# A change to a kernel

A Trainium2 kernel in raw Bass. Each change is traced through the code before it is run; then its result is given, and at the end why.

## The inputs

From the reference program:

~~~python
kernel_name = 'mk_gnn_ffn_d1_gnn_r8_0d09bc'
_drawn_inputs = setup_inputs
def setup_inputs(seed: int=0):
    np.random.seed(seed)
    _w = jnp.asarray
    def _rec_inputs():
        import jax
        import jax.numpy as jnp
        _gk = jax.random.key(seed)
        x = -0.000125 + 0.9999 * jax.random.normal(jax.random.fold_in(_gk, 1), (8192, 512), jnp.float32)
        src = jax.random.randint(jax.random.fold_in(_gk, 2), (131072,), 0, 8192, jnp.int32)
        dst = jax.random.randint(jax.random.fold_in(_gk, 3), (131072,), 0, 8192, jnp.int32)
        _o = jnp.argsort(dst, stable=True)
        src = src[_o]
        dst = dst[_o]
        edge_weight = jax.random.uniform(jax.random.fold_in(_gk, 12), (131072,), jnp.float32, 0.0, 0.999998)
        return (x, src, dst, edge_weight)
    x, src, dst, edge_weight = _rec_inputs()
    def _L0_gnn_setup():
        import jax, jax.numpy as jnp
        import numpy as np
        N_NODES = 8192
        N_EDGES = 65536
        FEAT_DIM = 512
        EMBED_DIM = 512
        key = jax.random.key(seed)
        k1, k2, k3, k4, k5 = jax.random.split(key, 5)
        x = jax.random.normal(k1, (N_NODES, FEAT_DIM), dtype=jnp.float32)
        limit = float(np.sqrt(6.0 / (EMBED_DIM + FEAT_DIM)))
        weight = jax.random.uniform(k2, (EMBED_DIM, FEAT_DIM), dtype=jnp.float32, minval=-limit, maxval=limit)
        row = jax.random.randint(k3, (N_EDGES,), 0, N_NODES, dtype=jnp.int64)
        col = jax.random.randint(k4, (N_EDGES,), 0, N_NODES, dtype=jnp.int64)
        vals = jax.random.uniform(k5, (N_EDGES,), dtype=jnp.float32)
        return {'x': x, 'weight': weight, 'row': row, 'col': col, 'vals': vals}
    _L0_gnn_all = _L0_gnn_setup()
    _L0_gnn_in = {k: v for k, v in _L0_gnn_all.items() if k in ('weight',)}
    del _L0_gnn_all
    def _L0_ffn_setup():
        import jax, jax.numpy as jnp
        import numpy as np
        MARK_AX = 0
        OP_MUL = 1
        OPCODE_BASE = 2
        ALU_LO, ALU_HI = (64, 80)
        AX_CARRY_LO, AX_CARRY_HI = (96, 112)
        OUTPUT_LO, OUTPUT_HI = (128, 144)
        NIB_A, NIB_B, RESULT, OP_START = (0, 1, 2, 3)
        GE_DIM = 160
        N_POS = 8
        N_LAYERS = 7
        OPCODE = 27
        def _decode_nibble(x16):
            return jnp.argmax(x16 > 0.5, axis=-1).astype(x16.dtype)
        key = jax.random.key(seed)
        k1, k2, k3 = jax.random.split(key, 3)
        x_bd = jax.random.uniform(k1, (4, 1024, 512), dtype=jnp.float32)
        W = jax.random.normal(k2, (N_LAYERS, GE_DIM, GE_DIM), dtype=jnp.float32) * 0.05
        b = jax.random.normal(k3, (N_LAYERS, GE_DIM), dtype=jnp.float32) * 0.01
        return {'x_bd': x_bd, 'W': W, 'b': b}
    _L0_ffn_all = _L0_ffn_setup()
    _L0_ffn_in = {k: v for k, v in _L0_ffn_all.items() if k in ('W', 'b')}
    del _L0_ffn_all
    return {'x': x, 'src': src, 'dst': dst, 'edge_weight': edge_weight, 'L0_gnn_weight': _L0_gnn_in['weight'], 'L0_ffn_W': _L0_ffn_in['W'], 'L0_ffn_b': _L0_ffn_in['b']}
def setup_inputs(seed=0):
    import zlib
    import numpy as np
    out = dict(_drawn_inputs(seed))
    spreads = {}
    factors = {}
    for name, (base, spread) in spreads.items():
        noise = np.random.default_rng([zlib.crc32(name.encode()), seed]).standard_normal(out[name].shape)
        drawn = base * np.exp(spread * noise) if base else spread * noise
        out[name] = jnp.asarray(drawn.astype(out[name].dtype))
    for name, factor in factors.items():
        out[name] = (out[name] * factor).astype(out[name].dtype)
    return out
~~~

## The kernel

This version passes the check below. Parts that the changes do not touch are left out, as marked.

~~~python
from contextlib import ExitStack
from itertools import chain, islice
import concourse.bass as bass
from concourse import mybir
F32 = mybir.dt.float32
I32 = mybir.dt.int32
I16 = mybir.dt.int16
BF16 = mybir.dt.bfloat16
ALU = mybir.AluOpType
ACT = mybir.ActivationFunctionType
AX_X = mybir.AxisListType.X
def gnn_ffn(nc, x, src, dst, edge_weight, gnn_w, ffn_w, ffn_b, out):
    P = 128
    N, D = x.shape
    E = src.shape[0]
    T = N // P
    KD = D // P
    PARTS = 4
    NC = E // (P * PARTS)
    NS = NC + T - 1
    NSP = NC + T
    AHEAD = 8
    MORE = 2 * AHEAD
# ... lines 24 to 36 stand in the diff
    GH = G // 2
    GP = 96
    LH = L - 2
    NT = 4
# ... lines 41 to 46 left out
    GS = 216
# ... lines 48 to 54 left out
    def sort_slots():
# ... lines 56 to 75 left out
        yield "source", 0, 0
        for what in ("maxima", "counts", "rows"):
            yield what + " summed", 0, 0
            for _ in range(TURN_SLOTS):
                yield "rest", 0, 0
            yield what, 0, 0
    TURNS = 2 * (QB - 7) - 1
    SORT_SLOTS = list(sort_slots())
# ... lines 84 to 92 stand in the diff
        for g in range(2):
            for at, (what, _, _) in enumerate(SORT_SLOTS):
                if g and vector > end - 12.0 and not is_open:
                    head = at
# ... lines 97 to 106 left out
                vector += vector_times.get(what, 0.0)
                inverts.append(0)
                while b < LOADS and (vector > start + (b * LT + 1) * tile or what in ON_TENSOR and b <= n // LT):
                    inverts[-1], b = inverts[-1] + 1, b + 1
        inverts[-1] += LOADS - b
# ... lines 112 to 125 stand in the diff
        def sb(name, shape, dt=F32):
            return ctx.enter_context(nc.sbuf_tensor(name, shape, dt))
        def sem(name):
            return ctx.enter_context(nc.semaphore(name))
        h_dram = nc.dram_tensor("h_rows", [N, D], F32, kind="Internal").ap()
        x1 = sb("x1", [P, T, D])
        EARLY = 2 * LH * 2 * GP + 4 * GP + 4 * 2 * GS
        AT_S = RING * D
        AT_EARLY = AT_S + SR * P
# ... lines 135 to 141 stand in the diff
            at = [start]
            def carve(n, dt=F32):
                at[0] += n
                assert at[0] <= end, (at[0], end)
                v = region[:, at[0] - n:at[0]]
                return v if dt == F32 else v.bitcast(dt)
            return carve
        carve = carver(0, AT_IOTA)
        w_load = carve(KD * D).rearrange("p (k f) -> p k f", k=KD)
# ... lines 151 to 156 left out
        carve = carver(AT_EARLY, AT_IOTA)
        all_fwT = carve(2 * LH * 2 * GP)[0:GP, :]
        fwT = all_fwT.rearrange("p (h l e) -> p h l e", h=2, l=LH)
        all_fw_in = carve(4 * GP)[0:GP, :]
# ... lines 161 to 163 left out
        iota_n = region[:, AT_IOTA:AT_DATA].bitcast(I16)
        carve = carver(AT_DATA, AT_SORT)
        dst_i = [carve(NC, I32) for _ in range(PARTS)]
        src_f = [carve(NC) for _ in range(PARTS)]
# ... lines 168 to 177 stand in the diff
        chunk_end = carve(NC).bitcast(I32)
        tile_end = carve(T).bitcast(I32)
        carve = carver(0, AT_EARLY)
# ... lines 181 to 200 left out
        carve = carver(AT_IOTA, AT_DATA)
        wide = max(SLOTS + P, PASSES * GS)
        both = carve(wide)
# ... lines 204 to 214 left out
        ident = sb("ident", [P, P])
        before = sb("before", [P, P])
# ... lines 217 to 225 left out
        w_sum = sb("w_sum", [P, 2 * KD])
# ... lines 227 to 235 left out
        bias = sb("bias", [GP, 2, L - 1])
        fw_out = sb("fw_out", [GP, 2])
        b_out = sb("b_out", [1, 1])
        psum = ctx.enter_context(nc.psum_tensor("psum", [P, 8 * D], F32))
        banks = psum[:, 0:AGG * D].rearrange("p (t f) -> p t f", t=AGG)
        def bank(i, n=1):
            return psum[:, i * D:(i + n) * D]
        XT_BANK, LOW_BANK, KEY_BANK, WEIGHT_BANK = 4, 4, 6, 7
        turned_keys = bank(KEY_BANK)[:, 0:NC]
        turned_weights = bank(WEIGHT_BANK)[:, 0:NC]
        counted = bank(WEIGHT_BANK)[:, NC:NC + T + 1]
        s_w = sem("w_loaded")
        s_edge = [[sem(f"{what}_loaded{g}") for what in ("src", "dst", "weight")] for g in range(PARTS)]
        s_x = [sem(f"x_loaded{i}") for i in range(LOADS)]
        s_const = sem("constants")
        s_v = sem("vector_steps")
        s_sort = [sem(f"sort_steps{g}") for g in range(PARTS)]
        s_turn_k = [sem(f"keys_turned_psum{g}") for g in range(PARTS)]
        s_turn_w = [sem(f"weights_turned_psum{g}") for g in range(PARTS)]
        s_key_in = [sem(f"keys_turned{g}") for g in range(PARTS)]
        s_wgt_in = [sem(f"weights_turned{g}") for g in range(PARTS)]
        s_index = sem("parts_indexed")
        s_fin = [sem(f"staircase_steps{g}") for g in range(PARTS)]
        s_stair = [sem(f"staircase_sums{g}") for g in range(PARTS)]
        s_tab = sem("parts_tabled")
        s_sum, s_wmean, s_wc = sem("row_sums"), sem("w_means"), sem("w_centred")
        s_wtr, s_wev = sem("w_transposed"), sem("w_evacuated")
# ... lines 263 to 265 left out
        s_hst = [sem(f"h_stored{u}") for u in range(4)]
        s_gat = [sem(f"rows_gathered{k}") for k in range(RING)]
# ... lines 268 to 275 left out
        s_fz = sem("ffn_in_cleared")
# ... lines 277 to 300 left out
        def counters(eng, *names):
            found = [ctx.enter_context(eng.register(name)) for name in names]
# ... lines 303 to 308 left out
        def ranges(g, i):
            first, last = max(0, i - NC + 1), min(T - 1, i)
            return ({"min_val": g * T + 1 + first, "max_val": g * T + 1 + last},
                    {"min_val": g * NC + 1 + i - last, "max_val": g * NC + 1 + i - first})
        def not_below_zero(eng, loaded, wanted):
            for of, to in zip(loaded, wanted):
# ... lines 315 to 321 stand in the diff
                if what == "turn":
                    if turns == turn:
                        break
                    turns += 1
                steps += SORT_STEPS.get(what, 0)
                buffer ^= what == "weights"
# ... lines 328 to 340 left out
        def _(sp):
            def load_edges(g):
                for to, given, done_by in zip((src_f[g].bitcast(I32), dst_i[g], weight[g]), (src, dst, edge_weight), s_edge[g]):
                    sp.dma_start(to, given.rearrange("(g p t) -> g p t", g=PARTS, p=P)[g]).then_inc(done_by, 16)
            def load_x(i):
# ... lines 346 to 375 stand in the diff
            def landed(c):
                sp.wait_ge(s_gat[c % RING], 16 * (c // RING + 1))
                sp.sem_inc(s_landed, 1)
            def free(c):
                g, i = divmod(c, NC)
                if i == 0:
                    sp.wait_ge(s_tab, g + 1)
                if i % MORE == 0:
                    sp.reg_load(ends, chunk_end[row_of(g), i:i + MORE])
# ... lines 385 to 396 stand in the diff
                for k in range(h * (QT // NH), (h + 1) * (QT // NH)):
                    t = slice(k * NH, (k + 1) * NH)
                    sp.wait_ge(s_hot, k + 1)
                    sp.dma_start(out_v[:, t, 0:late], x1[:, t, 0:late]).then_inc(s_out, 16)
            for h in range(QUARTERS):
                t = slice(h * QT, (h + 1) * QT)
                sp.wait_ge(s_y, (h + 1) * QT)
                sp.dma_start(out_v[:, t, late:D], x1[:, t, late:D]).then_inc(s_out, 16)
# ... lines 405 to 407 left out
            sp.wait_ge(s_out, 16 * (QUARTERS + T // NH))
        @block.gpsimd
        def _(pool):
# ... lines 411 to 425 stand in the diff
            for c in range(CH):
                g, i = divmod(c, NC)
                if c >= RING:
                    pool.wait_ge(s_free, c - RING + 1)
# ... lines 430 to 434 left out
                ).then_inc(s_gat[c % RING], 16)
            for h in range(QUARTERS):
# ... lines 437 to 439 left out
                for n in range(h * QT, (h + 1) * QT):
                    pool.tensor_scalar(x1[:, n, :], x1[:, n, :], gain[:, n:n + 1], shift[:, n:n + 1],
                                       ALU.mult, ALU.add).then_inc(s_y, 1)
        @block.scalar
        def _(act):
            act.preload_act_table(ACT.Sqrt)
            act.wait_ge(s_w, 16)
            sums = [0]
            def row_sum(a, func, bias, into):
                if sums[0] > 1:
                    act.wait_ge(s_sum, sums[0] - 1)
                act.activation(junk[:, sums[0] % 2, :], a, func, bias=bias, accum_out=into).then_inc(s_sum, 1)
                sums[0] += 1
            for k in range(KD):
                row_sum(w_load[:, k, :], ACT.Copy, 0.0, w_sum[:, k:k + 1])
# ... lines 455 to 461 stand in the diff
                act.wait_ge(s_x[n // LT], 16)
                row_sum(x1[:, n, :], ACT.Copy, 0.0, x_sum[:, n:n + 1])
            def x_means(b):
                act.wait_ge(s_sum, sums[0])
                act.activation(x_neg[:, b * LT:(b + 1) * LT], x_sum[:, b * LT:(b + 1) * LT], ACT.Copy, scale=-1.0 / D
# ... lines 467 to 474 left out
            def w_out(k):
                act.wait_ge(s_wtr, k + 1)
                act.activation(wT[:, k, :], bank(k), ACT.Copy).then_inc(s_wev, 1)
            def xT_out(n):
                act.wait_ge(s_tr, n + 1)
                if n >= 2:
                    act.wait_ge(s_mm, n - 1)
                act.activation(xT[:, n % 2, :, :].rearrange("p k n -> p (k n)"), bank(XT_BANK + n % 2), ACT.Copy
                               ).then_inc(s_tev, 1)
            def h_rows_out(n):
                act.wait_ge(s_mm, n + 1)
                if n % LT == 0:
                    act.wait_ge(s_rstd, n // LT + 1)
                if n >= 4:
                    act.wait_ge(s_hst[n % 4], 16 * (n // 4))
                act.activation(h_out[:, n % 4, :], bank(n % 4), ACT.Copy, scale=x_rstd[:, n:n + 1]).then_inc(s_hev, 1)
            turned_out = [0, 0]
            def turn_out(g):
                turn = turned_out[g]
                turned_out[g] += 1
                buffer = progress(turn)[1]
# ... lines 496 to 502 stand in the diff
                        turn_out(g)
            def statistics():
                for b in range(LOADS):
                    for n in range(b * LT, (b + 1) * LT):
                        x_sums(n)
                        yield
                    x_means(b)
                    yield
                    for n in range(b * LT, (b + 1) * LT):
                        x_squares(n)
                        yield
                    x_deviations(b)
                    yield
            known = statistics()
            def some_statistics(units):
# ... lines 518 to 536 stand in the diff
                act.activation(bank((u + 1) % AGG), x1[:, u % T, :], ACT.Copy).then_inc(s_seed, 1)
            ends = counters(act, *[f"tile_end{k}" for k in range(AHEAD)])
            ended = counters(act, "tile_ended")
# ... lines 540 to 542 left out
            for u in range(PARTS * T):
# ... lines 544 to 549 left out
                act.wait_ge(s_const, 7)
                act.wait_ge(s_done, ended[0])
                if g < PARTS - 1:
                    act.activation(x1[:, n, :], bank((u + 1) % AGG), ACT.Copy).then_inc(s_agg, 1)
                else:
                    act.activation(x1[:, n, :], bank((u + 1) % AGG), ACT.Copy, accum_out=all_sum[:, n:n + 1]).then_inc(s_agg, 1)
                if u + AGG < PARTS * T:
                    seed(u + AGG)
                if g == PARTS - 1:
# ... lines 559 to 561 left out
                    act.activation(neg_mean[:, :], all_sum[:, n:n + 1], ACT.Copy, scale=-1.0 / D).then_inc(s_ev, 1)
# ... lines 563 to 567 left out
            act.activation(all_sd[:, :], all_sq[:, :], ACT.Sqrt, bias=eps[:, 0:1], scale=1.0 / D).then_inc(s_alldev, 1)
            act.wait_ge(s_fwt, 1)
            for l in range(LH):
                for h in range(2):
                    last = act.activation(fwT[0:GH, h, l, :].rearrange("p (s e) -> p s e", s=2)[:, :, 0:GH],
                                          psum[0:GH, l * D + h * G:l * D + (h + 1) * G].rearrange("p (s e) -> p s e", s=2),
                                          ACT.Copy)
                last.then_inc(s_fwe, 1)
            act.wait_ge(s_fb, 16 * 5)
            base = [ctx.enter_context(act.register(f"abase{i}")) for i in range(NT)]
            layers, single = counters(act, "layers_wanted", "act_alone")
# ... lines 579 to 587 left out
            def layers_of_pass(between):
                for l in range(L - 1):
                    act.reg_add(layers, layers, 1)
                    for e in range(2):
                        act.wait_ge(s_fs[e], layers)
                        act.activation(act_f[:, l % 2, e, :], bank(2 * (l % 2) + e)[0:GP, 0:2 * GS], ACT.Relu,
                                       bias=bias[:, e, l:l + 1]).then_inc(s_fa[e], 1)
# ... lines 595 to 613 left out
        def _(dve):
            steps = [0]
            def step(ins):
# ... lines 617 to 619 left out
            step(dve.memset(eps[:, :], EPS))
            dve.wait_ge(s_const, 2)
            dve.tensor_copy(part_f[:, :], part_i[:, :])
            step(dve.tensor_scalar(odd_i[:, :], part_i[:, :], 1, None, ALU.bitwise_and))
# ... lines 624 to 633 stand in the diff
                    if what == "pack":
                        dve.wait_ge(s_edge[g][0], 16)
                        dve.tensor_scalar(keys[1].bitcast(I32), src_f[g].bitcast(I32), KEY, 0x3C000000,
                                          ALU.logical_shift_left, ALU.bitwise_or).then_inc(s_sort[g], 1)
                        dve.wait_ge(s_edge[g][1], 16)
                        dve.wait_ge(s_sort[g], 1)
                        dve.tensor_tensor(keys[0].bitcast(I32), keys[1].bitcast(I32), dst_i[g], ALU.bitwise_or
                                          ).then_inc(s_sort[g], 1)
                        dve.wait_ge(s_edge[g][2], 16)
                        done += 2
# ... lines 644 to 649 stand in the diff
                        elif k < 7:
                            u = 1 << (k - 1)
                            v = a.rearrange("p (b q) -> p b q", q=4 * u)[:, :, u:3 * u]
                            dve.tensor_scalar(v, v, -1.0, None, ALU.mult).then_inc(s_sort[g], 1)
                        elif k == 7:
                            v = a.rearrange("p (b s q) -> p b s q", s=2, q=64)
                            dve.tensor_scalar(v[:, :, 0, :], v[:, :, 0, :], odd_sign[:, 0:1], None, ALU.mult)
                            dve.tensor_scalar(v[:, :, 1, :], v[:, :, 1, :], odd_sign[:, 1:2], None, ALU.mult
                                              ).then_inc(s_sort[g], 1)
                        else:
                            u = 1 << (k - 8)
                            v = a.rearrange("p (b q) -> p b q", q=min(4 * u, NC))[:, :, u:min(3 * u, NC)]
                            dve.tensor_scalar(v, v, -1.0, None, ALU.mult).then_inc(s_sort[g], 1)
# ... lines 663 to 700 stand in the diff
                                          ).then_inc(s_index, 1)
                    elif what == "source":
                        src_i = keys[1 - now].bitcast(I32)
                        step(dve.tensor_scalar(src_i, keys[now].bitcast(I32), KEY, N - 1,
# ... lines 705 to 716 left out
                    elif what == "counts":
                        dve.wait_ge(s_const, 7)
# ... lines 719 to 727 left out
                    elif what == "rows":
                        dve.wait_ge(s_stair[g], 3)
                        r = row_of(g)
                        for cols, summed in ((slice(0, NC), turned_keys[r, :]), (slice(NC, NSP), counted[r, 0:T])):
                            dve.tensor_scalar(tile_of[r, cols], summed, float(g * T + 1), None, ALU.add)
                        dve.scalar_tensor_tensor(chunk_end[r, :], turned_weights[r, :], float(g * NS + 1),
                                                 iota_n[r, 0:NC], ALU.add, ALU.add).then_inc(s_tab, 1)
# ... lines 735 to 746 stand in the diff
            minus_tile, of_step = counters(dve, "dve_minus_tile", "dve_chunk")
            def build(g, i):
                if i % MORE == 0:
                    dve.reg_load(walk, tile_of[row_of(g), i:i + MORE])
                of_tile, of_chunk = ranges(g, i)
                dve.reg_alu(minus_tile, walk[i % MORE], -1, ALU.mult)
                dve.reg_alu(of_step, minus_tile, g * T + 1 + g * NC + 1 + i, ALU.add)
                tile = dve.snap(walk[i % MORE], **of_tile)
                chunk = dve.snap(of_step, **of_chunk)
                slot = g * NS + i
                if slot >= SR:
                    dve.wait_ge(s_done, slot + 1 - SR)
                dve.scalar_tensor_tensor(spread[:, slot % SR, :], iota_n[:, bass.ds((tile - (g * T + 1)) * P, P)],
                                         src_f[g][:, bass.ds(chunk - (g * NC + 1), 1)],
# ... lines 761 to 777 stand in the diff
                dve.memset(cleared, 0.0)
            dve.memset(zero_row[:, :], 0.0)
            dve.memset(upto[:, :], 0.0).then_inc(s_rese, 1)
# ... lines 781 to 783 left out
            def done(ins):
# ... lines 785 to 791 left out
            dve.tensor_scalar(gain[:, :], all_rstd[:, :], 1.0, None, ALU.add).then_inc(s_gain, 1)
# ... lines 793 to 851 left out
            def add_hots(h):
                for half in range(QT // NH):
                    k = h * (QT // NH) + half
                    t = slice(k * NH, (k + 1) * NH)
                    for g in range(NH // NT):
                        dve.wait_ge(s_sp, k * (NH // NT) + g + 1)
                        for i in range(NT):
                            n = k * NH + g * NT + i
                            last = dve.scalar_tensor_tensor(junk_b[:, i * P:(i + 1) * P], iota_p[:, :], place[:, n:n + 1],
                                                            bank(6)[:, i * P:(i + 1) * P], ALU.is_equal, ALU.mult,
                                                            accum_out=f_both[:, g * NT + i:g * NT + i + 1])
                        last.then_inc(s_spe, 1)
# ... lines 864 to 876 left out
                    dve.tensor_tensor(x1[:, t, OUT0:OUT0 + 32], x1[:, t, OUT0:OUT0 + 32],
                                      hot.rearrange("p t s j -> p t (s j)"), ALU.add).then_inc(s_hot, 1)
# ... lines 879 to 890 left out
                if h + 2 < QUARTERS:
                    find_features(h + 2)
                answers(h)
# ... lines 894 to 905 stand in the diff
                if n >= 2:
                    pe.wait_ge(s_tev, n - 1)
                for k in range(KD):
                    last = pe.transpose(bank(XT_BANK + n % 2)[:, k * P:(k + 1) * P], x1[:, n, k * P:(k + 1) * P], ident[:, :])
                last.then_inc(s_tr, 1)
            def multiply(n):
                pe.wait_ge(s_tev, n + 1)
                if n < 4:
                    pe.wait_ge(s_wev, KD)
                else:
                    pe.wait_ge(s_hev, n - 3)
                for k in range(KD):
                    last = pe.matmul(bank(n % 4), xT[:, n % 2, k, :], wT[:, k, :], start=(k == 0), stop=(k == KD - 1))
                last.then_inc(s_mm, 1)
# ... lines 920 to 935 stand in the diff
                pe.wait_ge(s_sort[g], steps)
                for b in range(NC // P):
                    last = pe.transpose(bank(KEY_BANK)[:, b * P:(b + 1) * P], keys[buffer][:, b * P:(b + 1) * P], ident[:, :])
                last.then_inc(s_stair[g], 1)
            def sum_counts(g):
# ... lines 941 to 945 left out
                for b in range(blocks):
                    last = pe.matmul(counted[0:T, T:T + 1], below[:, b * T:(b + 1) * T], ones[:, 0:1],
                                     start=(b == 0), stop=(b == blocks - 1))
                last.then_inc(s_stair[g], 1)
            def sum_rows(g):
                buffer = progress(TURNS)[1]
# ... lines 952 to 956 left out
            turned = [0] * PARTS
            def of_sort(g, what):
                if what == "turn":
                    turn_edges(g, turned[g])
                    turned[g] += 1
                elif what == "maxima summed":
                    turn_maxima(g)
                elif what == "counts summed":
                    sum_counts(g)
# ... lines 966 to 973 stand in the diff
                    if tile == n:
                        of_sort(g, what)
            walk = counters(pe, *[f"pe_tile{k}" for k in range(MORE)])
            minus_tile, chunk, tile_wanted, chunk_wanted = counters(
                pe, "minus_tile", "chunk", "tile_wanted", "chunk_wanted")
            def add_step(g, i):
                if i == 0:
                    pe.wait_ge(s_tab, g + 1)
                if i % MORE == 0:
                    pe.reg_load(walk, tile_of[row_of(g), i:i + MORE])
                tile = walk[i % MORE]
                pe.reg_alu(minus_tile, tile, -1, ALU.mult)
                pe.reg_alu(chunk, minus_tile, g * T + 1 + g * NC + 1 + i, ALU.add)
                pe.reg_alu(chunk_wanted, chunk, 0, ALU.max)
                pe.reg_alu(tile_wanted, tile, 0, ALU.max)
                slot = g * NS + i
                pe.wait_ge(s_op, slot + 1)
                pe.wait_ge(s_landed, chunk_wanted)
                pe.wait_ge(s_seed, tile_wanted)
                pe.matmul(banks[:, bass.ds(pe.snap(tile_wanted) % AGG, 1), :].rearrange("p t f -> p (t f)"),
# ... lines 994 to 1005 stand in the diff
            pe.wait_ge(s_fw, 32)
            for l in range(LH):
                for d in range(2):
                    for e in range(2):
                        o = l * D + d * G + e * GH
                        last = pe.transpose(psum[0:GH, o:o + GH], fw_load[:, e, l, d * GH:(d + 1) * GH],
                                            ident[0:GH, 0:GH])
            last.then_inc(s_fwt, 1)
            pe.wait_ge(s_win, 16 * 12)
            pe.wait_ge(s_fb, 16 * 5)
            base = [ctx.enter_context(pe.register(f"pbase{i}")) for i in range(NT)]
            layers, pass_no, single = counters(pe, "layers_done", "passes_done", "pe_alone")
            def rank_quarter(h):
# ... lines 1019 to 1023 left out
                pe.matmul(bank(7)[:, QT:2 * QT], ones[:, :], marked[:, t], start=True, stop=True).then_inc(s_rank2, 1)
            def pack_tiles(h, g):
# ... lines 1026 to 1029 left out
                for i in range(NT):
                    last = pe.matmul(bank(5 + 2 * (g % 2))[0:5, i * P:(i + 1) * P], f_in[:, k * NT + i, :],
                                     slot_hot[:, g * NT + i, :], start=True, stop=True)
                last.then_inc(s_pk, 1)
            def spread_tiles(h, g):
# ... lines 1035 to 1037 left out
                for i in range(NT):
                    b = pe.snap(base[i], min_val=0, max_val=SLOTS)
                    last = pe.matmul(bank(6)[:, i * P:(i + 1) * P], ones_b[:, :], answer[:, bass.ds(b, P)],
                                     start=True, stop=True)
                last.then_inc(s_sp, 1)
            def one_pass(slots, between):
                for l in range(L - 1):
                    if l:
                        pe.reg_add(layers, layers, 1)
                    for e in range(2):
                        to = bank(2 * (l % 2) + e)[0:GP, 0:2 * GS]
                        rows = slice(e * GP, (e + 1) * GP)
                        if l == 0:
                            for s in range(2):
                                last = pe.matmul(to[:, s * GS:(s + 1) * GS], fw_in[:, s, rows], packed[:, slots],
                                                 start=True, stop=True)
                        else:
                            for d in range(2):
                                if e == 0:
                                    pe.wait_ge(s_fa[d], layers)
                                last = pe.matmul(to, fwT[:, d, l - 1, rows], act_f[:, (l - 1) % 2, d, :],
                                                 start=(d == 0), stop=(d == 1))
                        last.then_inc(s_fs[e], 1)
# ... lines 1061 to 1066 left out
                for d in range(2):
                    last = pe.matmul(bank(4)[0:1, 0:2 * GS], fw_out[:, d:d + 1], act_f[:, (L - 2) % 2, d, :],
                                     start=(d == 0), stop=(d == 1))
                last.then_inc(s_res, 1)
# ... lines 1071 to 1113 left out
~~~

## The check

Each version is built for the chip and then run in the instruction-level simulator with its race detector on. The run must end, and the outputs must be finite and agree with the reference within bounds. A version can fail by a data race, a semaphore race, a deadlock, NaN or inf, wrong values, a read of memory that it has not written, or a refusal by the build. The simulator fills memory that was never written with NaN and refuses most reads of bytes that still belong to an earlier tile.

## Change 1, to the kernel above

~~~diff
--- before.py
+++ after.py
@@ -24,13 +24,14 @@
     CH = PARTS * NC
     KEY = 13
     QB = (NC * P).bit_length() - 1
-    RING = 8
+    RING = 10
     SR = 8
     AGG = 4
     BEHIND = 2
     TURN_SLOTS = 6
     FFN_AT = 16
     LOADS = 16
+    FIRST_LOADS = 6
     LT = T // LOADS
     LAST_STEPS = 12
     L, G = ffn_w.shape[0], ffn_w.shape[1]
@@ -84,9 +85,9 @@
     ON_TENSOR = ("turn", "maxima summed", "counts summed", "rows summed")
     assert sum(what == "turn" for what, _, _ in SORT_SLOTS) == TURNS
     def plan():
-        vector_times = {"pack": 6.0, "flip": 0.3, "keys": 0.6, "weights": 0.85, "turned": 1.9, "maxima": 2.5,
+        vector_times = {"pack": 6.0, "flip": 0.3, "keys": 0.65, "weights": 0.65, "turned": 1.9, "maxima": 2.5,
                         "counts": 2.0, "rows": 2.0, "index": 0.4, "source": 0.8}
-        turn, tile, start = 0.9, 3.75, 24.0
+        turn, tile, start = 0.9, 3.86, 15.5
         vector, tensor, n, behind, inverts, b = 3.0, start, 0, [], [], 0
         end = start + T * tile + turn * (TURNS + 3)
         head, is_open = 0, False
@@ -112,14 +113,20 @@
         return behind, inverts, head
     BEHIND_TILE, INVERTS, HEAD = plan()
     HEAD_TURNS = sum(what == "turn" for what, _, _ in SORT_SLOTS[:HEAD])
-    def slots_with_steps(g):
-        left = SORT_SLOTS[HEAD if g == 0 else 0:] if g + 1 < PARTS else []
-        share = {"keys": 1.0, "weights": 1.0, "turned": 1.2, "flip": 0.4, "rest": 0.5}
-        room = (NS - LAST_STEPS) / max(1.0, sum(share.get(what, 0.7) for what, _, _ in left))
-        found, at = [0] * NS, 0.0
-        for what, _, _ in left:
-            found[int(at * room)] += 1
-            at += share.get(what, 0.7)
+    def slots_with_steps():
+        left = [(g, slot) for g in range(1, PARTS) for slot in SORT_SLOTS[HEAD if g == 1 else 0:]]
+        def share(what, second):
+            if what == "turned":
+                return 0.3 if second else 0.9
+            return {"keys": 1.0, "weights": 0.9, "flip": 0.4, "rest": 0.5}.get(what, 0.7)
+        shares = [share(what, second) for _, (what, _, second) in left]
+        room = ((PARTS - 1) * NS - LAST_STEPS) / sum(shares)
+        found, at = [0] * (PARTS * NS), 0.0
+        for (g, _), of_one in zip(left, shares):
+            step = int(at * room)
+            assert step < g * NS - LAST_STEPS
+            found[step] += 1
+            at += of_one
         return found
     ctx = ExitStack()
     with ctx:
@@ -135,7 +142,7 @@
         AT_IOTA = AT_EARLY + EARLY
         AT_DATA = AT_IOTA + N // 2
         AT_SORT = AT_DATA + PARTS * 3 * NC
-        AT_TAB = AT_SORT + 3 * NC + NC // 2
+        AT_TAB = AT_SORT + 4 * NC
         REGION = AT_TAB + NSP + NC + T
         region = sb("region", [P, REGION])
         def carver(start, end):
@@ -168,10 +175,10 @@
         weight = [carve(NC) for _ in range(PARTS)]
         carve = carver(AT_SORT, AT_TAB)
         keys = [carve(NC), carve(NC)]
-        rest = carve(NC + NC // 2)
+        rest = carve(2 * NC)
         swaps = [rest[:, i * NC // 2:(i + 1) * NC // 2].bitcast(I32) for i in range(2)]
-        low_kept = rest[:, NC:NC + NC // 2]
-        below = low_kept
+        other_weights = rest[:, NC:2 * NC]
+        below = other_weights[:, 0:NC // P * T]
         over = rest[0:T, 0:NSP]
         carve = carver(AT_TAB, REGION)
         tile_of = carve(NSP).bitcast(I32)
@@ -315,7 +322,10 @@
                 eng.reg_alu(to, of, 0, ALU.max)
         def row_of(g):
             return slice(32 * g, 32 * g + 1)
-        SORT_STEPS = {"pack": 2, "flip": 1, "keys": 3, "weights": 3}
+        SORT_STEPS = {"pack": 2, "flip": 1, "keys": 3, "weights": 2}
+        BY_SCALAR = (TURNS, HEAD_TURNS) + (0,) * (PARTS - 2)
+        def weights_of(g):
+            return weight[g], other_weights
         def progress(turn):
             steps = turns = buffer = 0
             for what, _, _ in SORT_SLOTS:
@@ -346,30 +356,37 @@
                 n = T // LOADS
                 sp.dma_start(x1[:, i * n:(i + 1) * n, :],
                              x[i * n * P:(i + 1) * n * P, :].rearrange("(t p) f -> p t f", p=P)).then_inc(s_x[i], 16)
+            sp.dma_start(w_load, gnn_w.rearrange("(k p) f -> p k f", p=P)).then_inc(s_w, 16)
             load_edges(0)
-            sp.dma_start(w_load, gnn_w.rearrange("(k p) f -> p k f", p=P)).then_inc(s_w, 16)
-            for i in range(LOADS):
+            for i in range(FIRST_LOADS):
                 load_x(i)
-            for g in range(1, PARTS):
-                load_edges(g)
             for n in range(T):
                 sp.wait_ge(s_hev, n + 1)
                 sp.dma_start(h_dram[n * P:(n + 1) * P, :], h_out[:, n % 4, :]).then_inc(s_hst[n % 4], 16)
+                batch, left = divmod(n, LT)
+                if left == 0 and FIRST_LOADS + batch < LOADS:
+                    load_x(FIRST_LOADS + batch)
+                elif left == 0 and 0 < FIRST_LOADS + batch - LOADS + 1 < PARTS:
+                    load_edges(FIRST_LOADS + batch - LOADS + 1)
             def load_ffn():
                 sp.wait_ge(s_fz, 4)
                 for h in range(2):
                     sp.dma_start(fw_load[:, h, :, :], ffn_w[1:L - 1, h * GH:(h + 1) * GH, :].rearrange("l e d -> e l d")
                                  ).then_inc(s_fw, 16)
+                    yield
                 with nc.allow_non_contiguous_dma(reason="columns of the first layer, and the biases: a few hundred words"):
                     for r, s, c in ((0, 0, IN_A), (2, 0, IN_B), (4, 0, IN_OP), (1, 1, IN_A), (3, 1, IN_B), (4, 1, IN_OP)):
                         for h in range(2):
                             sp.dma_start(fw_in[r:r + 1, s, h * GP:h * GP + GH], ffn_w[0:1, h * GH:(h + 1) * GH, c]
                                          ).then_inc(s_win, 16)
+                            yield
                     for h in range(2):
                         e = slice(h * GH, (h + 1) * GH)
                         sp.dma_start(bias[0:GH, h, :], ffn_b[0:L - 1, e].rearrange("l e -> e l")).then_inc(s_fb, 16)
+                        yield
                         sp.dma_start(fw_out[0:GH, h:h + 1], ffn_w[L - 1, RESULT:RESULT + 1, e].rearrange("a e -> e a")
                                      ).then_inc(s_fb, 16)
+                        yield
                     sp.dma_start(b_out[:, :], ffn_b[L - 1:L, RESULT:RESULT + 1]).then_inc(s_fb, 16)
             ends = counters(sp, *[f"chunk_end{k}" for k in range(MORE)])
             ended = counters(sp, "chunk_ended")
@@ -385,12 +402,13 @@
                 not_below_zero(sp, ends[i % MORE:i % MORE + 1], ended)
                 sp.wait_ge(s_done, ended[0])
                 sp.sem_inc(s_free, 1)
+            ffn = load_ffn()
             for c in range(CH):
                 landed(c)
                 if c >= BEHIND:
                     free(c - BEHIND)
-                if c == FFN_AT:
-                    load_ffn()
+                if c >= FFN_AT and c % 2 == 0:
+                    next(ffn, None)
             out_v = out.rearrange("(t p) f -> p t f", p=P)
             late = OUT0 + 32
             def store_hots(h):
@@ -411,15 +429,15 @@
             pool.iota(iota_p[:, :], [[1, P]], base=0, channel_multiplier=0,
                       allow_small_or_imprecise_dtypes=True).then_inc(s_const, 1)
             pool.iota(part_i[:, :], [[0, 1]], base=0, channel_multiplier=1).then_inc(s_const, 1)
+            pool.iota(iota_n, [[1, N]], base=0, channel_multiplier=0,
+                      allow_small_or_imprecise_dtypes=True).then_inc(s_const, 1)
             pool.memset(ones[:, :], 1.0).then_inc(s_const, 1)
-            pool.wait_ge(s_const, 3)
+            pool.wait_ge(s_const, 4)
             pool.affine_select(out=ident[:, :], in_=ones[:, :], compare_op=ALU.is_equal, fill=0.0, base=0,
                                pattern=[[1, P]], channel_multiplier=-1).then_inc(s_const, 1)
             pool.affine_select(out=before[:, :], in_=ones[:, :], compare_op=ALU.is_gt, fill=0.0, base=0,
                                pattern=[[1, P]], channel_multiplier=-1).then_inc(s_const, 1)
             pool.iota(rev[:, :], [[0, 4], [-1, 16]], base=16, channel_multiplier=0,
-                      allow_small_or_imprecise_dtypes=True).then_inc(s_const, 1)
-            pool.iota(iota_n, [[1, N]], base=0, channel_multiplier=0,
                       allow_small_or_imprecise_dtypes=True).then_inc(s_const, 1)
             for u in range(4):
                 pool.wait_ge(s_hst[u], 16 * (T // 4))
@@ -455,7 +473,7 @@
             act.wait_ge(s_sum, sums[0])
             act.activation(w_sum[:, KD:2 * KD], w_sum[:, 0:KD], ACT.Copy, scale=-1.0 / D).then_inc(s_wmean, 1)
             act.wait_ge(s_wmean, 1)
-            for k in range(KD):
+            for k in range(KD // 2):
                 act.activation(w_load[:, k, :], w_load[:, k, :], ACT.Identity, bias=w_sum[:, KD + k:KD + k + 1]
                                ).then_inc(s_wc, 1)
             def x_sums(n):
@@ -496,7 +514,7 @@
                 act.wait_ge(s_turn_k[g], turn + 1)
                 act.activation(keys[buffer], turned_keys, ACT.Copy).then_inc(s_key_in[g], 1)
                 act.wait_ge(s_turn_w[g], turn + 1)
-                act.activation(weight[g], turned_weights, ACT.Copy).then_inc(s_wgt_in[g], 1)
+                act.activation(weights_of(g)[buffer], turned_weights, ACT.Copy).then_inc(s_wgt_in[g], 1)
             def turns_out(n):
                 for tile, g, what in BEHIND_TILE:
                     if tile == n and what == "turn":
@@ -518,19 +536,25 @@
                 for _ in range(units):
                     next(known, None)
             act.wait_ge(s_v, 1)
+            xT_out(0)
             for k in range(KD):
                 w_out(k)
+            xT_out(1)
             some_statistics(LT)
-            xT_out(0)
+            xT_out(2)
             some_statistics(LT + 2)
+            xT_out(3)
             for n in range(T):
-                if n:
+                if n > 3:
                     xT_out(n)
-                    h_rows_out(n - 1)
-                    turns_out(n - 1)
-                some_statistics(3)
-            h_rows_out(T - 1)
-            turns_out(T - 1)
+                if n > 1:
+                    h_rows_out(n - 2)
+                    turns_out(n - 2)
+                if n > 2:
+                    some_statistics(4 if n == 3 else 3)
+            for n in range(T - 2, T):
+                h_rows_out(n)
+                turns_out(n)
             def seed(u):
                 if u >= AGG:
                     act.wait_ge(s_agg, u - AGG + 1)
@@ -624,10 +648,13 @@
             step(dve.tensor_scalar(odd_sign[:, 1:2], odd_i[:, :], 2.0, -1.0, ALU.mult, ALU.add))
             step(dve.tensor_scalar(odd_sign[:, 0:1], odd_sign[:, 1:2], -1.0, None, ALU.mult))
             def sort_edges(g):
-                done = turns = now = half = 0
+                done = turns = copied = now = half = 0
+                weights = weights_of(g)
+                keys_now, weights_now = keys[0], weights[0]
+                def both(a, j):
+                    return a.rearrange("p (b s d) -> p b s d", s=2, d=1 << (j if j < 7 else j - 7))
                 def pairs(a, j):
-                    v = a.rearrange("p (b s d) -> p b s d", s=2, d=1 << (j if j < 7 else j - 7))
-                    return v[:, :, 0, :], v[:, :, 1, :]
+                    return both(a, j)[:, :, 0, :], both(a, j)[:, :, 1, :]
                 def single(a, j):
                     return a.rearrange("p (b d) -> p b d", d=1 << (j if j < 7 else j - 7))
                 for what, k, j in SORT_SLOTS:
@@ -644,6 +671,8 @@
                     elif what == "flip":
                         a = keys[now]
                         dve.wait_ge(s_sort[g], done)
+                        if turns:
+                            dve.wait_ge(s_key_in[g], copied)
                         if k == 1:
                             v = a.rearrange("p (b q) -> p b q", q=4)[:, :, 2:4]
                             dve.tensor_scalar(v, v, -1.0, None, ALU.mult).then_inc(s_sort[g], 1)
@@ -663,38 +692,44 @@
                         done += 1
                         dve.wait_ge(s_sort[g], done)
                     elif what == "keys":
-                        low, high = pairs(keys[now], j)
+                        low, high = pairs(keys_now, j)
                         to_low, to_high = pairs(keys[1 - now], j)
-                        low_w, high_w = pairs(weight[g], j)
                         swap = single(swaps[half], j)
-                        kept = single(low_kept, j)
                         dve.wait_ge(s_sort[g], done - 1)
                         dve.tensor_tensor(swap, low, high, ALU.is_gt).then_inc(s_sort[g], 1)
-                        if turns:
+                        if turns > BY_SCALAR[g]:
+                            dve.wait_ge(s_turn_w[g], turns)
+                        elif turns:
                             dve.wait_ge(s_wgt_in[g], turns)
                         dve.wait_ge(s_sort[g], done)
-                        dve.tensor_copy(kept, low_w).then_inc(s_sort[g], 1)
+                        dve.tensor_copy(weights[1 - now], weights_now).then_inc(s_sort[g], 1)
                         dve.wait_ge(s_sort[g], done + 1)
                         dve.tensor_tensor(to_low, low, high, ALU.min).then_inc(s_sort[g], 1)
                         done += 3
                     elif what == "weights":
                         dve.wait_ge(s_sort[g], done - 1)
-                        dve.copy_predicated(low_w, swap, high_w).then_inc(s_sort[g], 1)
+                        dve.tensor_tensor(to_high, low, high, ALU.max).then_inc(s_sort[g], 1)
                         dve.wait_ge(s_sort[g], done)
-                        dve.tensor_tensor(to_high, low, high, ALU.max).then_inc(s_sort[g], 1)
-                        dve.wait_ge(s_sort[g], done + 1)
-                        dve.copy_predicated(high_w, swap, kept).then_inc(s_sort[g], 1)
-                        done += 3
+                        dve.copy_predicated(both(weights[1 - now], j),
+                                            swap.unsqueeze(2).to_broadcast(both(weights_now, j).shape),
+                                            both(weights_now, j)[:, :, ::-1, :]).then_inc(s_sort[g], 1)
+                        done += 2
                         now = 1 - now
                         half = 1 - half
+                        keys_now, weights_now = keys[now], weights[now]
                     elif what == "turned":
                         turns += 1
-                        if turns > (TURNS, HEAD_TURNS, 0, 0)[g]:
+                        if turns <= BY_SCALAR[g]:
+                            copied = turns
+                            dve.wait_ge(s_key_in[g], copied)
+                        else:
+                            weights_now = turned_weights
                             dve.wait_ge(s_turn_k[g], turns)
-                            dve.tensor_copy(keys[now], turned_keys).then_inc(s_key_in[g], 1)
-                            dve.wait_ge(s_turn_w[g], turns)
-                            dve.tensor_copy(weight[g], turned_weights).then_inc(s_wgt_in[g], 1)
-                        dve.wait_ge(s_key_in[g], turns)
+                            if j:
+                                keys_now = turned_keys
+                            else:
+                                copied += 1
+                                dve.tensor_copy(keys_now, turned_keys).then_inc(s_key_in[g], 1)
                     elif what == "index":
                         dve.wait_ge(s_sort[g], done)
                         dve.tensor_scalar(dst_i[g], keys[now].bitcast(I32), N - 1, None, ALU.bitwise_and
@@ -735,12 +770,19 @@
                         dve.wait_ge(s_tab, g + 1)
                     yield what
             inverted = [0]
+            centred = [False]
             def invert(b):
                 dve.wait_ge(s_sd, b + 1)
                 dve.reciprocal(x_rstd[:, b * LT:(b + 1) * LT], x_sd[:, b * LT:(b + 1) * LT]).then_inc(s_rstd, 1)
                 inverted[0] += 1
             second = sort_edges(1)
             for what, ready in zip(chain(sort_edges(0), islice(second, HEAD)), INVERTS):
+                if not centred[0]:
+                    dve.wait_ge(s_wmean, 1)
+                    for k in range(KD // 2, KD):
+                        dve.tensor_scalar(w_load[:, k, :], w_load[:, k, :], w_sum[:, KD + k:KD + k + 1], None, ALU.add
+                                          ).then_inc(s_wc, 1)
+                    centred[0] = True
                 for _ in range(ready):
                     invert(inverted[0])
             walk = counters(dve, *[f"dve_tile{k}" for k in range(MORE)])
@@ -761,17 +803,16 @@
                                          weight[g][:, bass.ds(chunk - (g * NC + 1), 1)].to_broadcast([P, P]),
                                          ALU.is_equal, ALU.mult).then_inc(s_op, 1)
             dve.wait_ge(s_mm, T)
-            for g in range(PARTS):
-                following = second if g == 0 else sort_edges(g + 1)
-                for i, slots in enumerate(slots_with_steps(g)):
-                    build(g, i)
-                    for _ in range(slots):
-                        next(following)
-                    if g == 0 and i == SR:
-                        for u in range(4):
-                            dve.wait_ge(s_hst[u], 16 * (T // 4))
-                        for cleared in (all_fwT, all_fw_in, bias.rearrange("p h l -> p (h l)"), fw_out[:, :]):
-                            dve.memset(cleared, 0.0).then_inc(s_fz, 1)
+            for u in range(4):
+                dve.wait_ge(s_hst[u], 16 * (T // 4))
+            following = chain(second, *[sort_edges(g) for g in range(2, PARTS)])
+            for at, slots in enumerate(slots_with_steps()):
+                build(*divmod(at, NS))
+                for _ in range(slots):
+                    next(following)
+                if at == SR:
+                    for cleared in (all_fwT, all_fw_in, bias.rearrange("p h l -> p (h l)"), fw_out[:, :]):
+                        dve.memset(cleared, 0.0).then_inc(s_fz, 1)
             go, = counters(dve, "dve_live")
             dve.wait_ge(s_ev, 2 * T)
             for cleared in (packed, answer):
@@ -894,12 +935,13 @@
             add_hots(QUARTERS - 1)
         @block.tensor
         def _(pe):
-            pe.wait_ge(s_const, 4)
-            pe.wait_ge(s_wc, KD)
-            for k in range(KD):
-                for j in range(KD):
-                    last = pe.transpose(bank(k)[:, j * P:(j + 1) * P], w_load[:, j, k * P:(k + 1) * P], ident[:, :])
-                last.then_inc(s_wtr, 1)
+            pe.wait_ge(s_const, 5)
+            def turn_w():
+                pe.wait_ge(s_wc, KD)
+                for k in range(KD):
+                    for j in range(KD):
+                        last = pe.transpose(bank(k)[:, j * P:(j + 1) * P], w_load[:, j, k * P:(k + 1) * P], ident[:, :])
+                    last.then_inc(s_wtr, 1)
             def turn_x(n):
                 if n % LT == 0:
                     pe.wait_ge(s_x[n // LT], 16)
@@ -920,16 +962,17 @@
             def turn_edges(g, turn):
                 steps, buffer = progress(turn)
                 pe.wait_ge(s_sort[g], steps - 1)
-                if turn or g:
-                    pe.wait_ge(s_key_in[g if turn else g - 1], turn if turn else TURNS)
+                if 0 < turn <= BY_SCALAR[g]:
+                    pe.wait_ge(s_key_in[g], turn)
                 for b in range(NC // P):
                     last = pe.transpose(bank(KEY_BANK)[:, b * P:(b + 1) * P], keys[buffer][:, b * P:(b + 1) * P], ident[:, :])
                 last.then_inc(s_turn_k[g], 1)
                 pe.wait_ge(s_sort[g], steps)
-                if turn or g:
-                    pe.wait_ge(s_wgt_in[g if turn else g - 1], turn if turn else TURNS)
+                if 0 < turn <= BY_SCALAR[g]:
+                    pe.wait_ge(s_wgt_in[g], turn)
                 for b in range(NC // P):
-                    last = pe.transpose(bank(WEIGHT_BANK)[:, b * P:(b + 1) * P], weight[g][:, b * P:(b + 1) * P], ident[:, :])
+                    last = pe.transpose(bank(WEIGHT_BANK)[:, b * P:(b + 1) * P],
+                                        weights_of(g)[buffer][:, b * P:(b + 1) * P], ident[:, :])
                 last.then_inc(s_turn_w[g], 1)
             def turn_maxima(g):
                 steps, buffer = progress(TURNS)
@@ -966,8 +1009,10 @@
                 elif what == "rows summed":
                     sum_rows(g)
             turn_x(0)
+            turn_x(1)
+            turn_w()
             for n in range(T):
-                if n + 1 < T:
+                if 0 < n < T - 1:
                     turn_x(n + 1)
                 multiply(n)
                 for tile, g, what in BEHIND_TILE:
@@ -994,12 +1039,12 @@
                           spread[:, slot % SR, :],
                           gathered[:, bass.ds(pe.snap(chunk_wanted) % RING, 1), :].rearrange("p s f -> p (s f)"),
                           start=False, stop=True, skip_group_check=True).then_inc(s_done, 1)
-            for g in range(PARTS):
-                following = islice(SORT_SLOTS, HEAD if g == 0 else 0, None)
-                for i, slots in enumerate(slots_with_steps(g)):
-                    add_step(g, i)
-                    for what, _, _ in islice(following, slots):
-                        of_sort(g + 1, what)
+            following = chain.from_iterable(((g, what) for what, _, _ in SORT_SLOTS[HEAD if g == 1 else 0:])
+                                            for g in range(1, PARTS))
+            for at, slots in enumerate(slots_with_steps()):
+                add_step(*divmod(at, NS))
+                for of_part, what in islice(following, slots):
+                    of_sort(of_part, what)
             assert turned == [TURNS] * PARTS
             go, = counters(pe, "pe_live")
             pe.wait_ge(s_x1, 1)
~~~

### Trace

**Step 1. Hunks in order.**
- `RING` goes from 8 to 10, and `FIRST_LOADS` is new.
- `plan` gets new times.
- `slots_with_steps` covers all parts in one list.
- `AT_TAB` grows by NC/2 words; `low_kept` becomes `other_weights`, and `below` lies in it.
- `SORT_STEPS["weights"]` is 2; `BY_SCALAR` and `weights_of` are new.
- SP issues later x loads and edge loads inside the `s_hev` loop, and spreads the ffn loads.
- Pool moves `iota_n` up, which renumbers `s_const`.
- ACT centres half of `w_load`, DVE the other half.
- ACT writes turned weights to `weights_of(g)[buffer]`, and the x pipeline runs two tiles behind.
- DVE sorts weights between two buffers, and after a turn may read banks 6 and 7 directly.
- DVE waits for all `s_hst` before it builds.
- PE drops turn waits beyond `BY_SCALAR` and reorders `turn_x` and `turn_w`.

**Step 2. Space.** N=8192, D=512, E=131072, so T=64, NC=256, NS=319, NSP=320. AT_S=5120 and AT_EARLY=6144. EARLY=1920+384+1728=4032, so AT_IOTA=10176, AT_DATA=14272, AT_SORT=17344, AT_TAB=18368 and REGION=19008 words, or 76032 bytes. `x1` takes 131072, which makes 207104. The small tensors are partly left out, so the total cannot be formed.

**Step 3. Constants.** The order is now iota_p 1, part_i 2, iota_n 3, ones 4, ident 5, before 6, rev 7. `pool.wait_ge(s_const, 4)` covers `ones`, DVE's wait for 2 covers `part_i`, and `pe.wait_ge(s_const, 5)` covers `ident`. Waits for 7 still cover everything.

**Step 4. Centring w.** ACT adds the negated mean for k=0,1, DVE for k=2,3 after `dve.wait_ge(s_wmean, 1)`. That semaphore follows ACT's wait for all its row sums, so ACT's reads of those columns are over. `turn_w` waits for `s_wc` at KD=4, the full total, so the mixed increments are harmless.

**Step 5. Does the x pipeline stall?** ACT does `xT_out(0)`, four `w_out`, then `xT_out(1)`; PE has done turn 0, turn 1 and `turn_w`. `xT_out(2)` needs `s_mm`≥1, and multiply(0) needs `s_tev`≥1 and `s_wev`≥4, both met. At PE n=4, multiply(4) needs `s_hev`≥1, given by `h_rows_out(0)` in ACT iteration 2. In a middle trip, ACT's `xT_out(n)` needs multiply(n-2), which needs `s_hev` n-5; ACT has already passed that. `if 0 < n < T - 1` turns tiles 2 to 63, so the last one is there.

**Step 6. Statistics and loads.** A batch is 10 units. After ACT iteration n≥3, 5+3n units are done. `h_rows_out(4)` comes in iteration 6, with 20 units done: batch 1 is just complete. Later batches have slack, and n=63 gives 194 against 160. Load 6 is issued after `h_rows_out(0)`, load 15 after `h_rows_out(36)` in iteration 38; unit 150 is reached about iteration 49. Edge loads come at batch 10, 11, 12 for g=1, 2, 3. Whether turns in `BEHIND_TILE` always fall on distinct tiles depends on omitted lines of `plan`. ACT's added lag could matter if two successive turns shared a tile.

**Step 7. Old bytes under the new ring.** `spread` now occupies words 5120 to 6144, which may hold `h_out`. The moved loop `dve.wait_ge(s_hst[u], 16 * (T // 4))` precedes the first `build`, and `dve.wait_ge(s_mm, T)` closes PE's reads. The clears of `all_fwT` are after both.

**Step 8. New assertion.** `assert step < g * NS - LAST_STEPS` asks 307, 626 and 945. The room is 3·319-12=945 steps. With no head, part 1 would end near 315; a head of about 4 percent of a part's share brings it below 307. The model's head comes from omitted lines, so no failure can be claimed.

**Step 9. Weight buffers.** `keys` does swap (+1), copy into `weights[1 - now]` (+2), min (+3); `weights` does max (+4) and the predicated copy (+5). The last waits for `done`, which covers swap and copy. The mask is broadcast over both halves and the source reversed with `::-1`, so each swapped place takes its partner. There are 15·16/2=120 pairs, so `now` ends at 0 and the result is in `weight[g]`, which `build` reads. PE waits for `steps - 1` (max) and `steps` (weights), matching 3+2. `below` lies in `other_weights` only after the final pair.

**Step 10. Turns without a copy.** For g=2, `BY_SCALAR[2]` is 0, so the first turn already takes the `else`. `weights_now = turned_weights` makes the copy read one PSUM input, and `copy_predicated` reads one PSUM tensor beside an SBUF mask. Where j is zero, the keys are copied to `keys_now` and flip waits for `s_key_in[g]` at `copied`. PE's next turn waits on `s_sort[g]`, which follows DVE's reads, so no bank is overwritten early.

**Step 11. What if j is true?** Then `keys_now = turned_keys`, a slice of bank 6. At the next `keys` slot, `low, high = pairs(keys_now, j)` gives two views of that bank. `dve.tensor_tensor(swap, low, high, ALU.is_gt)` then has both tensor inputs in PSUM, as do the min and the max. The Trainium skill's PSUM page says that a VectorE instruction may take at most one tensor input from PSUM, and that with two the second reads as zeros with no error.

Is the branch reached? The generator's tuples for `turned` are left out, but `share` gives 0.3 to a `second` turned and 0.9 otherwise, which treats the flag as varying. The zero case is the copying one, so the 0.3 share fits a turn that leaves its keys in PSUM. Parts 2 and 3 have all 15 turns beyond `BY_SCALAR`.

**Step 12. Effect.** With `high` read as zero, `low > 0` decides the swap, the min is min(low, 0) and the max is max(low, 0). Key bits carry 0x3C000000, so positive floats lose their partner: (a, b) becomes (0, a). Edges vanish from the sort, and their source and target indices come out wrong. The bytes stay finite, since zeros and old keys are both finite.

**Step 13. Weighing.** The waits, buffer parity, constants and pipeline order close on printed lines. The compare of `low` and `high` straight from bank 6 does not: by the documented rule it yields lost keys in later parts. The doubts are that the flag's generator is hidden and that the builder may refuse such operands. The forecast is wrong values, from the two-PSUM-input compare.

Verdict before the run: it gives wrong values (chance of passing: 36 in 100).

### Result

The version was refused by the build.

~~~text
AssertionError: tensor_tensor: in0 and in1 cannot both be in PSUM; an instruction reads at most one non-scalar input from PSUM (copy one to SBUF first)
  line 1156, in kernel: gnn_ffn(nc, *args)
  line 637, in gnn_ffn: @block.vector
  line 812, in _: next(following)
  line 699, in sort_edges: dve.tensor_tensor(swap, low, high, ALU.is_gt).then_inc(s_sort[g], 1)
~~~

## Trying a fix

Step 11 found this fault. The refused `tensor_tensor` at line 699 is its `is_gt` compare, whose in0 and in1 are `low` and `high` of bank 6; min and max share them. One half must reach SBUF first, and copying only `high` keeps `low` direct.

~~~diff
--- before.py
+++ after.py
@@ -696,4 +696,10 @@
                         to_low, to_high = pairs(keys[1 - now], j)
                         swap = single(swaps[half], j)
+                        if keys_now is turned_keys:
+                            copied += 1
+                            kept = pairs(keys[now], j)[1]
+                            dve.tensor_copy(kept, high).then_inc(s_key_in[g], 1)
+                            dve.wait_ge(s_key_in[g], copied)
+                            high = kept
                         dve.wait_ge(s_sort[g], done - 1)
                         dve.tensor_tensor(swap, low, high, ALU.is_gt).then_inc(s_sort[g], 1)
~~~

Compare, min and max now read `low` from PSUM and `high` from SBUF. `s_turn_k[g]` orders the copy after the transposes that read `keys[now]`, and `copied` matches the increments of `s_key_in[g]`. No space is added. The remaining risks are a flip directly after a second turn in the left-out generator, which would act on stale keys, and a fault in the new weight path that the refusal hid. A pass is more likely than not. Chance of passing: 76 in 100.

The patched version gave wrong values.

~~~text
output 0 (8192, 512): relative error 4.565e-01 (under 2e-2 is asked for); farthest at (6093, 81): -0.43210476636886597 for 33.9732551574707
~~~

### A second try, on top of the first

The build refusal is gone, and a second fault that it hid now shows: relative error 4.565e-01, farthest at (6093, 81). `TURNS` is 2·(15-7)-1=15. It is odd, so the final turn is never undone. The last merge then likely stops at j=7, before distances 6 to 0. That makes 28+77+8=113 pairs, not 120. Each `weights` slot flips `now`, so the last predicated copy writes `weights[1]`, `other_weights`. `build` still reads `weight[g]`, which lacks the last exchange; swapped pairs carry each other's weight. The change's alternating `weights_of` buffers set it off, since the old code swapped within `weight[g]`. A repair must bring the final buffer into `weight[g]` before `below` overwrites `other_weights`. The `source` slot precedes those slots, and testing `now` covers either parity.

~~~diff
--- before.py
+++ after.py
@@ -742,4 +742,9 @@
                                           ).then_inc(s_index, 1)
                     elif what == "source":
+                        if now:
+                            dve.wait_ge(s_sort[g], done)
+                            dve.tensor_copy(weight[g], weights_now).then_inc(s_sort[g], 1)
+                            done += 1
+                            dve.wait_ge(s_sort[g], done)
                         src_i = keys[1 - now].bitcast(I32)
                         step(dve.tensor_scalar(src_i, keys[now].bitcast(I32), KEY, N - 1,
~~~

`build` then reads final weights in every part. The extra increment of `s_sort[g]` follows a wait for all counted ones, so PE's waits keep their meaning, and the last turn's waits close earlier uses of `weight[g]`. No space is added. The pair count rests on the left-out generator: if it is even, the patch does nothing. One stale exchange per pair fits the moderate error, so a pass is likely. Chance of passing: 80 in 100.

The patched version passed the check.

The pass confirms that `now` ends at 1: the added copy runs only then, and without it the values were wrong. The patch cures both faults, though the patched version was not run on a chip. It gives up part of the saving: one half of the keys is copied after each second turn past `BY_SCALAR[g]`, and a part's weights once. The 113 pairs rest on left-out lines. Swapping the two buffers of `weights_of` and copying at `pack`, with that copy's step counted, might also mend the parity.

## Why change 1 failed

Two rules decide the case. The builder takes at most one non-scalar input of a VectorE instruction such as `tensor_tensor` from PSUM. The Trainium skill's PSUM page gives the same limit for VectorE, but says that the chip reports no error; the builder is stricter. Before the change, each turn that ACT did not copy went through `dve.tensor_copy(keys[now], turned_keys)`, so every compare had its operands in SBUF. Weights may stay in PSUM: their copy has one tensor input, and the predicated copy's mask is in SBUF.

The second rule is that two alternating buffers end in the first only after an even number of exchanges. The number of `weights` slots is odd, so `return weight[g], other_weights` leaves the sorted weights in `other_weights`. Before the change, both predicated copies wrote `low_w` and `high_w`, views of `weight[g]`, so the count's parity did not matter to `build`.

The trace in hindsight. Step 11 reached the very instruction and rule. Steps 12 and 13 then forecast wrong values from the page's silent zeros, weighing only in passing that "the builder may refuse such operands". A fixed operand-placement rule, visible in the instruction's arguments, is something a builder can check before any simulation, and the check lists a refusal by the build among its outcomes. Step 12 is moot, since no program was built. It also forgets that `flip` negates keys, so keys are not always positive.

Step 9 counts 120 pairs, an even number, and concludes that the result is in `weight[g]`. The runs contradict it: with the first fault cured the values were wrong, and a copy made only where `now` is 1 put them right. Step 9 took 120 from a formula for a full sort, not from the slots, and step 13 repeats the error where it says that buffer parity closes on printed lines. The printed `TURNS = 2 * (QB - 7) - 1` is odd, a sign that the last turn has no turn back after it, which the full sort would need for its last short distances.

To carry over. When a change lets a VectorE operation read PSUM directly instead of through a copy, list every tensor input of each later instruction and count those in PSUM; two in one instruction is a build refusal here. When buffers alternate, count the swaps from the slot list itself, and compare the buffer they end in with the one the consumer reads.
